# A change to a kernel

A Trainium2 kernel in raw Bass. Each change is traced through the code before it is run; then its result is given, and at the end why.

## The inputs

The reference program's inputs, by name, type and shape:

~~~text
L0_attn_X: float32 [1, 2048, 256]
L0_attn_ln_g: float32 [256]
L0_attn_ln_b: float32 [256]
L0_attn_Wq: float32 [256, 256]
L0_attn_bq: float32 [256]
L0_attn_Wk: float32 [256, 256]
L0_attn_bk: float32 [256]
L0_attn_Wv: float32 [256, 256]
L0_attn_bv: float32 [256]
L0_attn_Wo: float32 [256, 256]
L0_attn_bo: float32 [256]
L0_ffn_SU_ug: float32 [256]
L0_ffn_SU_dp: float32 [1024]
L0_ffn_Wscale_ug: float32 [2048]
L0_ffn_Wscale_dp: float32 [256]
L0_ffn_W_up: float32 [1024, 256]
L0_ffn_W_gate: float32 [1024, 256]
L0_ffn_W_down: float32 [256, 1024]
~~~

## The kernel

This version passes the check below. Parts that the changes do not touch are left out, as marked.

~~~python
import concourse.bass as bass
from concourse import mybir
from contextlib import ExitStack
SEQ, D, HEADS, INTER = 2048, 256, 16, 1024
P = 128
DH = D // HEADS
TILES = SEQ // P
BW = 512
BLOCKS = SEQ // BW
TPB = BW // P
DC = D // P
IC = INTER // P
HG = 4
GROUPS = HEADS // HG
EPS = 1e-5
NEG = -1.0e30
LOWEST = -3.0e38
Q_SLOTS = (0, 0, 0, 1, 1, 2)
K_SLOTS = (0, 1, 2, 0, 1, 0)
ROWS = len(Q_SLOTS) * DH
MROWS = 3
NSLOT = 2 + BLOCKS - 1
PRING = 4
AVLAG = 2
C_G, C_B, C_BQ, C_BK, C_SUG, C_SDP, C_WUG, C_WDP = 0, 2, 4, 6, 8, 10, 18, 34
NCOLS = 36
LEAD = 10
MAX_TILES = ([10], [11, 12, 13], [14, 15], list(range(LEAD)))
def max_jobs(i):
    full, rem = divmod(i, TPB)
    jobs = [("diag", (0, 1, 2, 3), i * P, P, 0)]
    per = BW // (rem * P) if rem else 0
    for h in range(0, HG, per) if rem else ():
        jobs.append(("part", tuple(range(h, h + per)), full * BW, rem * P, 1))
    for f in range(full):
        for h in range(HG):
            jobs.append(("part", (h,), f * BW, BW, 2 + f))
    return jobs
def tile_steps(i):
    steps = [("max", i, k) for k in range(len(max_jobs(i)))]
    if i % TPB == TPB - 1:
        steps.append(("rowmax", i // TPB))
    return steps
def group_steps(last):
    steps, waiting = [], []
    pend_T, pend_norm = None, None
    for b in range(BLOCKS):
        work = []
        for i in MAX_TILES[b]:
# ... lines 50 to 57 left out
            work += more
        units = TPB * (b + 1)
        tail = 0
        if b == BLOCKS - 1 and not last:
            tail = len(tile_steps(LEAD - 1)) + len(tile_steps(LEAD - 2))
        body = len(work) - tail
        at = 0
        for j in range(units):
            steps.append(("exp", b, j))
            upto = body * (j + 1) // units
            steps += work[at:upto]
            at = upto
# ... lines 70 to 91 left out
def first_steps():
    steps, pend = [], None
    for i in range(LEAD):
        steps += tile_steps(i)
        if pend is not None:
            steps.append(("rowmaxT", pend))
            pend = None
        if i % TPB == TPB - 1:
            pend = i // TPB
    return steps
FIRST = first_steps()
FIRST_MAX = sum(s[0] == "max" for s in FIRST)
FIRST_RM = sum(s[0] == "rowmax" for s in FIRST)
GROUP_MAX = sum(len(max_jobs(i)) for i in range(TILES))
GROUP_UNITS = sum(TPB * (b + 1) for b in range(BLOCKS))
assert GROUP_MAX % 2 == 0 and GROUP_UNITS % PRING == 0
def unit_no(b, j):
    return sum(TPB * (x + 1) for x in range(b)) + j
def diag_no(b, j):
    return TPB * b + (j - TPB * b) + 1
def build(nc, X, ln_g, ln_b, Wq, bq, Wk, bk, Wv, bv, Wo, bo, SU_ug, SU_dp, Ws_ug, Ws_dp,
          W_up, W_gate, W_down, had, out):
    f32, bf16, f32r = mybir.dt.float32, mybir.dt.bfloat16, mybir.dt.float32r
    ALU = mybir.AluOpType
    ACT = mybir.ActivationFunctionType
    AX = mybir.AxisListType
# ... lines 118 to 120 left out
    with ctx:
        sem_of = {}
        def sem(name):
            sem_of[name] = ctx.enter_context(nc.semaphore(name))
            return sem_of[name]
        size = {f32: 4, f32r: 4, bf16: 2}
        top = [(nc.sbuf_base + 63) // 64 * 64]
        def area(nbytes):
            at = top[0]
            top[0] += (nbytes + 63) // 64 * 64
            return at
        def put(name, shape, dt, at=None):
            n = size[dt]
            for s in shape[1:]:
                n *= s
            if at is None:
                at = area(n)
            return nc.alloc_sbuf_tensor_at(name, shape, dt, offset=at), at + n
        def sb(name, shape, dt):
            return put(name, shape, dt)[0]
# ... lines 141 to 164 left out
        QA, _ = put("QA", [P, 2, HG, SEQ], bf16, a_ops)
        KA, _ = put("KA", [P, 2, HG, SEQ], bf16, a_ops + 2 * HG * SEQ * 2)
        a_v = area(TILES * D * 4)
        V, _ = put("V", [P, TILES, D], f32, a_v)
        a_vg = area(TILES * HG * 32 * 4)
        VG, _ = put("VG", [P, TILES, HG, 32], f32, a_vg)
        a_pr = area(PRING * HG * BW * 4)
        PR, _ = put("PR", [P, PRING, HG, BW], f32, a_pr)
# ... lines 173 to 175 left out
        O, _ = put("O", [P, TILES, D], f32, a_o)
        WUG = sb("WUG", [P, 2 * IC * D], f32)
        WD = sb("WD", [P, IC * D], f32)
# ... lines 179 to 188 left out
        WT, _ = put("WT", [P, DC, 2 * INTER], f32, a_pr)
        WDx, _ = put("WDx", [P, DC, INTER], f32, a_pr + 16384)
        WDT, _ = put("WDT", [P, IC, D], f32, a_pr)
# ... lines 192 to 201 left out
        UGl, n = put("UGl", [P, DC, 2 * INTER], f32r, n)
        Dh, n = put("Dh", [P, IC, D], f32r, a_v)
        Dl, n = put("Dl", [P, IC, D], f32r, n)
        OTh, n = put("OTh", [P, DC, BW], f32r, a_vg)
        OTl, n = put("OTl", [P, DC, BW], f32r, n)
# ... lines 207 to 214 left out
        psS = ctx.enter_context(nc.psum_tensor("psS", [P, 2, BW], f32))
        psT = ctx.enter_context(nc.psum_tensor("psT", [P, 4, BW], f32))
        psA = ctx.enter_context(nc.psum_tensor("psA", [P, BW], f32))
        psM = ctx.enter_context(nc.psum_tensor("psM", [P, BW], f32))
        psMb = psM[:, :].bitcast(bf16)
        scr = nc.dram_tensor("scr", (2, 3, D, SEQ), bf16, kind="Internal").ap()
# ... lines 221 to 241 left out
        mrows_in = [sem(f"mrows_in{i}") for i in range(2)]
        scores, probs, masked, av_done, av_out = (sem(n) for n in
            ("scores", "probs", "masked", "av_done", "av_out"))
        avT_done, recip_ready, norm_done = sem("avT_done"), sem("recip_ready"), sem("norm_done")
        xre_in, wo_in, xb_ready, wsplit_hi, wsplit = (sem(n) for n in
            ("xre_in", "wo_in", "xb_ready", "wsplit_hi", "wsplit"))
        oT, oT_hi, oT_split, o_proj, x1_ready = (sem(n) for n in
            ("oT", "oT_hi", "oT_split", "o_proj", "x1_ready"))
        var2, rstd2, xh2_ready, x2T, x2_hi, x2_split = (sem(n) for n in
            ("var2", "rstd2", "xh2_ready", "x2T", "x2_hi", "x2_split"))
        ug_mm, silu_ready, h_ready, h_hi, h_split, down_k, y_ready, y_out = (sem(n) for n in
            ("ug_mm", "silu_ready", "h_ready", "h_hi", "h_split", "down_k", "y_ready", "y_out"))
        block = ctx.enter_context(nc.Block())
        def at(t, par, *rest):
            v = t[rest[0], ds(par, 1), rest[1], rest[2]]
            return v.rearrange("p a n -> p (a n)")
        QK_ROUNDS = [(b, w, half) for b in range(BLOCKS) for w in range(2) for half in range(DC)]
        def down_bank(t):
            return (psS[:, 0, 0:D], psS[:, 1, 0:D], psA[:, 0:D], psM[:, 0:D])[t]
        @block.sync
        def _(sp):
            x_t = X.rearrange("a (t p) f -> p (a t) f", p=P)
            for b in range(BLOCKS):
                sp.dma_start(xin[:, b * TPB:(b + 1) * TPB, :],
                             x_t[:, b * TPB:(b + 1) * TPB, :]).then_inc(x_in[b], 16)
                if b == 0:
                    for c, v in ((C_G, ln_g), (C_B, ln_b), (C_BQ, bq), (C_BK, bk), (C_SUG, SU_ug),
                                 (C_SDP, SU_dp), (C_WUG, Ws_ug), (C_WDP, Ws_dp)):
                        v = v.rearrange("(c p) -> c p", p=P)
                        sp.dma_start(rows[c:c + v.shape[0], :], v).then_inc(rows_in, 16)
            for w, src in enumerate((Wq, Wk, Wv)):
                sp.dma_start(wa_raw[:, w, :, :], src.rearrange("(c p) n -> p c n", p=P)).then_inc(wa_in, 16)
            for dst, src in ((bv_all, bv), (bo_all, bo)):
                sp.dma_start(dst[:, :], src.rearrange("(a n) -> a n", a=1).to_broadcast([P, D]))\
                  .then_inc(bias_in, 16)
            sp.dma_start(hadp[:, :], had).then_inc(had_in, 16)
            for n, src in enumerate((W_up, W_gate)):
                sp.dma_start(wug_raw[:, n * IC:(n + 1) * IC, :],
                             src.rearrange("(t o) f -> o t f", o=P)).then_inc(wffn_in, 16)
            sp.dma_start(wd_raw, W_down.rearrange("(c o) i -> o c i", o=P)).then_inc(wffn_in, 16)
            for r, (b, w, half) in enumerate(QK_ROUNDS):
                sp.wait_ge(parts_ready, r + 1)
                sp.dma_start(scr[w, :, half * P:(half + 1) * P, b * BW:(b + 1) * BW]
                             .rearrange("s f n -> f s n"), parts[:, r % 3, :, :]).then_inc(scr_out[r % 3], 16)
            for i in range(3):
                sp.wait_ge(scr_out[i], 16 * len(QK_ROUNDS[i::3]))
            def load_group(g):
                for w, (dst, slots) in enumerate(((QA, Q_SLOTS), (KA, K_SLOTS))):
                    for s, part in enumerate(slots):
                        src = scr[w, part, ds(g * (HG * DH), HG * DH), :].rearrange("(h d) n -> d h n", d=DH)
                        sp.dma_start(dst[s * DH:(s + 1) * DH, ds(g % 2, 1), :, :]
                                     .rearrange("d a h n -> d (a h) n"), src).then_inc(ops_in, 16)
            def store_max(g, b, n):
                sp.wait_ge(mrows_ready, n + 1)
                for h in range(HG):
                    dst = QA[ROWS:ROWS + MROWS, ds(g % 2, 1), h, b * BW:(b + 1) * BW]\
                        .rearrange("m a (t q) -> m (a t) q", t=TPB)
                    sp.dma_start(dst, mrows[h * MROWS * TPB:(h + 1) * MROWS * TPB, b % 2, :])\
                      .then_inc(mrows_in[b % 2], 16)
            load_group(0)
            for s in FIRST:
                if s[0] == "rowmaxT":
                    store_max(0, s[1], s[1])
            def group(g, last):
                if not last:
                    sp.wait_ge(av_done, g * GROUP_UNITS)
                    sp.wait_ge(ops_in, (g + 1) * (16 * 12))
                    load_group(g + 1)
                n = 0
                for s in group_steps(last):
                    if s[0] == "rowmaxT":
                        nxt = s[1] * TPB + TPB - 1 < LEAD
                        store_max(g + 1 if nxt else g, s[1], g * BLOCKS + FIRST_RM + n)
                        n += 1
            with sp.Fori(0, GROUPS - 1) as g:
                group(g, False)
            group(GROUPS - 1, True)
            sp.wait_ge(av_done, GROUPS * GROUP_UNITS)
            sp.dma_start(X1[:, :, :], x_t).then_inc(xre_in, 16)
            sp.dma_start(wo_raw[:, :, :], Wo.rearrange("(c p) n -> p c n", p=P)).then_inc(wo_in, 16)
            out_t = out.rearrange("a (t p) f -> p (a t) f", p=P)
            with sp.Fori(0, BLOCKS) as b:
                sp.wait_ge(y_ready, b * TPB + TPB)
                sp.dma_start(out_t[:, ds(b * TPB, TPB), :], yst[:, :, :]).then_inc(y_out, 16)
            sp.wait_ge(y_out, 16 * BLOCKS)
        @block.gpsimd
        def _(pool):
            chain = [0]
            def link(ins):
                chain[0] += 1
                ins.then_inc(pool_link, 1)
                pool.wait_ge(pool_link, chain[0])
            nc.gpsimd.memset(halves[:, :], -0.5).then_inc(halves_ready, 1)
            nc.gpsimd.memset(identf[:, :], 0.0)
# ... lines 336 to 345 left out
            def power(n):
                pool.wait_ge(var_ready, n + 1)
                nc.gpsimd.tensor_tensor(out=rstd[:, n, :], in0=var_eps[:, n, :], in1=halves[:, :],
                                        op=ALU.pow).then_inc(rstd_ready, 1)
            pool.wait_ge(wa_in, 48)
            link(nc.gpsimd.tensor_copy(WAh[:, :, :, :], wa_raw[:, :, :, :]))
            link(nc.gpsimd.tensor_tensor(out=WAl[:, :, :, :], in0=wa_raw[:, :, :, :],
# ... lines 353 to 355 left out
            power(1)
            pool.wait_ge(rstd_ready, 2)
            nc.gpsimd.memset(KA[ROWS:ROWS + MROWS, :, :, :], 1.0).then_inc(consts_ready, 1)
            pool.wait_ge(consts_ready, 5)
            pool.wait_ge(had_in, 16)
            nc.gpsimd.tensor_scalar(hadm[:, :], hadp[:, :], -1.0, None, ALU.mult).then_inc(hadm_ready, 1)
            for r in range(len(QK_ROUNDS)):
                pool.wait_ge(rest_ready, r + 1)
                link(nc.gpsimd.tensor_copy(parts[:, r % 3, 1, :], part_rest[:, r % 2, :]))
                nc.gpsimd.tensor_tensor(out=parts[:, r % 3, 2, :], in0=part_rest[:, r % 2, :],
                                        in1=parts[:, r % 3, 1, :], op=ALU.subtract).then_inc(parts_ready, 1)
            pool.wait_ge(wffn_in, 48)
            pool.wait_ge(cols_ready, 1)
            for c in range(DC):
                link(nc.gpsimd.tensor_scalar(wd_raw[:, c, :], wd_raw[:, c, :], cols[:, C_WDP + c:C_WDP + c + 1],
# ... lines 371 to 383 left out
            def load_vg(g, c):
                src = V[:, c * TPB:(c + 1) * TPB, ds(g * (HG * DH), HG * DH)]\
                    .rearrange("p t (h d) -> p t h d", d=DH)
                nc.gpsimd.tensor_copy(VG[:, c * TPB:(c + 1) * TPB, :, 0:DH], src).then_inc(vg_ready, 1)
            pool.wait_ge(v_ready, TILES // 2)
            pool.wait_ge(v_proj, TILES // 2)
            for c in range(BLOCKS):
                load_vg(0, c)
            def split_max(b, n):
                pool.wait_ge(rowmax_ready, n + 1)
                if not (isinstance(n, int) and n < 2):
                    pool.wait_ge(mrowsT, n - 1)
                pool.sem_inc(pool_waited, 1)
                k = b % 2
                part = [mparts[:, k, :, m, :] for m in range(MROWS)]
# ... lines 399 to 401 left out
                for i, (o, a, minus) in enumerate(steps):
                    if minus is None:
                        ins = nc.gpsimd.tensor_copy(o, a)
                    else:
                        ins = nc.gpsimd.tensor_tensor(out=o, in0=a, in1=minus, op=ALU.subtract)
                    if i < 3:
                        ins.then_inc(pool_link, 1)
                        pool.wait_ge(pool_link, n * 3 + chain[0] + i + 1)
                        pool.sem_inc(pool_waited, 1)
                    else:
                        ins.then_inc(mparts_ready, 1)
            for s in FIRST:
                if s[0] == "rowmax":
                    split_max(s[1], s[1])
            def group(g, last):
                n = 0
                units = g * GROUP_UNITS
                for s in group_steps(last):
                    if s[0] == "rowmax":
                        split_max(s[1], g * BLOCKS + FIRST_RM + n)
                        n += 1
                    elif s[0] == "exp" and s[2] >= TPB * s[1]:
                        _, b, j = s
                        u = unit_no(b, j)
                        off = (j - TPB * b) * P
                        pool.wait_ge(probs, (units + u) * 2 + 2)
                        pool.sem_inc(pool_waited, 1)
                        v = PR[:, u % PRING, :, off:off + P]
                        nc.gpsimd.affine_select(out=v, in_=v, compare_op=ALU.is_ge, fill=0.0, base=0,
                                                pattern=[[0, HG], [1, P]], channel_multiplier=-1)\
                            .then_inc(masked, 1)
                    elif s[0] == "av" and s[1] == BLOCKS - 1 and s[2] % TPB == TPB - 1 and not last:
                        pool.wait_ge(av_done, units + unit_no(s[1], s[2]) + 1)
                        pool.sem_inc(pool_waited, 1)
                        load_vg(g + 1, s[2] // TPB)
            with pool.Fori(0, GROUPS - 1) as g:
                group(g, False)
            group(GROUPS - 1, True)
            pool.wait_ge(xre_in, 16)
            for b in range(BLOCKS):
                v = X1[:, b * TPB:(b + 1) * TPB, :]
                nc.gpsimd.tensor_tensor(out=v, in0=v, in1=bo_all[:, :].unsqueeze(1).to_broadcast([P, TPB, D]),
                                        op=ALU.add).then_inc(xb_ready, 1)
            for b in range(BLOCKS):
                k = b * TPB
                pool.wait_ge(var2, b + 1)
                nc.gpsimd.tensor_tensor(out=rstd[:, 0, k:k + TPB], in0=var_eps[:, 0, k:k + TPB],
                                        in1=halves[:, k:k + TPB], op=ALU.pow).then_inc(rstd2, 1)
        @block.scalar
        def _(act):
            act.wait_ge(cols_ready, 1)
            def norm_x(b):
                for c in range(DC):
                    n = b * DC + c
                    act.wait_ge(xT, n + 1)
                    if n >= 2:
                        act.wait_ge(xsplit, n - 1)
                    nc.scalar.activation(xnf[:, n % 2, :], psS[:, n % 2, :], ACT.Identity,
                                         bias=cols[:, C_B + c:C_B + c + 1],
                                         scale=cols[:, C_G + c:C_G + c + 1]).then_inc(xnf_ready, 1)
# ... lines 462 to 501 left out
            def max_rows(b, n, before):
                act.wait_ge(mrowsT, n + 1)
                act.wait_ge(mrows_in[b % 2], before * (16 * HG))
                nc.scalar.activation(mrows[:, b % 2, :], psMb[0:MROWS * HG * TPB, 0:P], ACT.Copy)\
                    .then_inc(mrows_ready, 1)
# ... lines 507 to 509 left out
            def group(g, last):
                units = g * GROUP_UNITS
                n = 0
                for s in group_steps(last):
                    if s[0] == "rowmaxT":
                        max_rows(s[1], g * BLOCKS + FIRST_RM + n, g * (BLOCKS // 2) + (FIRST_RM + n) // 2)
                        n += 1
                    elif s[0] == "exp":
                        _, b, j = s
                        u = unit_no(b, j)
                        off = max(j - TPB * b, 0) * P
                        for pair in range(2):
                            act.wait_ge(scores, (units + u) * 2 + pair + 1)
                            if pair == 0:
                                act.wait_ge(av_done, units + u + first_free(g, u))
                            nc.scalar.activation(PR[:, u % PRING, 2 * pair:2 * pair + 2, off:BW],
                                                 psT[:, 2 * pair:2 * pair + 2, off:BW], ACT.Exp,
                                                 scale=float(DH) ** -0.5).then_inc(probs, 1)
                    elif s[0] == "avout":
                        b = s[1]
                        act.wait_ge(av_done, units + unit_no(b, TPB * (b + 1) - 1) + 1)
                        if b >= 2:
                            act.wait_ge(avT_done, g * BLOCKS + b - 1)
                        else:
                            act.wait_ge(avT_done, g * BLOCKS)
                        nc.scalar.activation(avT[:, b % 2, :], psA[:, :], ACT.Copy).then_inc(av_out, 1)
            def first_free(g, u):
                return 1 - PRING if u >= PRING else -u
            with act.Fori(0, GROUPS - 1) as g:
                group(g, False)
            group(GROUPS - 1, True)
            act.wait_ge(av_done, GROUPS * GROUP_UNITS)
            act.wait_ge(wo_in, 16)
            nc.scalar.activation(Woh[:, :, :], wo_raw[:, :, :], ACT.Copy).then_inc(wsplit_hi, 1)
            def hi_from_psum(full, done, n, dst, bank):
                act.wait_ge(full, n + 1)
                nc.scalar.activation(dst, bank, ACT.Copy).then_inc(done, 1)
            def split_big(k):
                if k < 2:
                    nc.scalar.activation(UGh[:, k, :], wug[:, k, :], ACT.Copy).then_inc(wsplit_hi, 1)
                else:
                    nc.scalar.activation(Dh[:, :, :], wd, ACT.Copy).then_inc(wsplit_hi, 1)
            def attn_out(b):
                for c in range(DC):
                    n = b * DC + c
                    act.wait_ge(oT, n + 1)
                    if b >= 1:
                        act.wait_ge(o_proj, 2 * b)
                    nc.scalar.activation(OTh[:, c, :], psS[:, c, :], ACT.Copy).then_inc(oT_hi, 1)
            def norm2(b):
                for c in range(DC):
                    n = b * DC + c
                    act.wait_ge(x2T, n + 1)
                    nc.scalar.activation(X2h[:, c, b * BW:(b + 1) * BW], psT[:, 2 + c, :], ACT.Copy)\
                        .then_inc(x2_hi, 1)
# ... lines 565 to 569 left out
                    norm2(b - 1)
            norm2(BLOCKS - 1)
            with act.Fori(0, BLOCKS) as b:
                for k in range(IC):
                    act.wait_ge(ug_mm, b * IC + k + 1)
                    if k >= 2:
                        act.wait_ge(h_ready, b * IC + k - 1)
                    else:
                        act.wait_ge(h_ready, b * IC + 0)
                    nc.scalar.activation(sg[:, k % 2, :], psT[:, 2 * (k % 2), :], ACT.Silu,
                                         scale=cols[:, C_WUG + IC + k:C_WUG + IC + k + 1])\
                        .then_inc(silu_ready, 1)
                    act.wait_ge(h_ready, b * IC + k + 1)
                    if k >= 4:
                        act.wait_ge(down_k, b * IC + k - 3)
                    else:
                        act.wait_ge(down_k, b * IC)
                    nc.scalar.activation(Hh[:, k % 4, :], hf[:, k % 2, :], ACT.Copy).then_inc(h_hi, 1)
        @block.vector
        def _(dve):
            chain = [0]
            def link(ins):
                chain[0] += 1
                ins.then_inc(dve_link, 1)
                dve.wait_ge(dve_link, chain[0])
            for b in range(BLOCKS):
                dve.wait_ge(x_in[b], 16)
# ... lines 597 to 614 left out
            def scale_x(b):
                for t in range(b * TPB, (b + 1) * TPB):
                    nc.vector.tensor_scalar(xin[:, t, :], xin[:, t, :], lnscale[:, t:t + 1],
                                            lnshift[:, t:t + 1], ALU.mult, ALU.add).then_inc(xh_ready, 1)
            def split_x(b):
                for c in range(DC):
                    n = b * DC + c
                    dve.wait_ge(xnf_ready, n + 1)
                    if b >= 2:
                        dve.wait_ge(v_proj, 2 * (b - 1))
                    link(nc.vector.tensor_copy(XTh[:, b % 2, c, :], xnf[:, n % 2, :]))
                    nc.vector.tensor_tensor(out=XTl[:, b % 2, c, :], in0=xnf[:, n % 2, :],
                                            in1=XTh[:, b % 2, c, :].bitcast(f32),
                                            op=ALU.subtract).then_inc(xsplit, 1)
# ... lines 629 to 654 left out
            def reduce_bank(i, k, n, bank):
                _, heads, _, width, slot = max_jobs(i)[k]
                dve.wait_ge(max_scores, n + 1)
                nc.vector.tensor_reduce(pmax[:, (i // TPB) % 2, i % TPB, heads[0]:heads[-1] + 1, slot],
                                        psS[:, bank, 0:len(heads) * width]
                                        .rearrange("p (h n) -> p h n", n=width),
                                        axis=AX.X, op=ALU.max).then_inc(max_done, 1)
            def block_max(b, banks, n):
                dve.wait_ge(max_done, banks)
                if not (isinstance(n, int) and n < 2):
                    dve.wait_ge(mparts_ready, n - 1)
                nc.vector.tensor_reduce(negmax[:, b % 2, :].rearrange("p (h t) -> p t h", t=TPB),
                                        pmax[:, b % 2, :, :, 0:2 + b],
                                        axis=AX.X, op=ALU.max, negate=True).then_inc(rowmax_ready, 1)
# ... lines 669 to 675 left out
            def group(g, last):
                n = m = 0
                for s in group_steps(last):
                    if s[0] == "max":
                        reduce_bank(s[1], s[2], g * GROUP_MAX + FIRST_MAX + n, (FIRST_MAX + n) % 2)
                        n += 1
                    elif s[0] == "rowmax":
                        block_max(s[1], g * GROUP_MAX + FIRST_MAX + n, g * BLOCKS + FIRST_RM + m)
                        m += 1
                    elif s[0] == "norm":
                        b = s[1]
                        dve.wait_ge(avT_done, g * BLOCKS + b + 1)
                        v = psM[:, :].rearrange("p (t h n) -> p t h n", t=TPB, h=HG)
                        nc.vector.reciprocal(recip[:, b % 2, :].rearrange("p (t h) -> p t h", t=TPB),
                                             v[:, :, :, DH]).then_inc(recip_ready, 1)
                        dve.wait_ge(recip_ready, g * BLOCKS + b + 1)
                        o = O[:, b * TPB:(b + 1) * TPB, ds(g * (HG * DH), HG * DH)]\
                            .rearrange("p t (h d) -> p t h d", d=DH)
                        r = recip[:, b % 2, :].rearrange("p (t h) -> p t h", t=TPB)\
                            .unsqueeze(3).to_broadcast([P, TPB, HG, DH])
                        nc.vector.tensor_tensor(out=o, in0=v[:, :, :, 0:DH], in1=r,
                                                op=ALU.mult).then_inc(norm_done, 1)
            with dve.Fori(0, GROUPS - 1) as g:
                group(g, False)
            group(GROUPS - 1, True)
            dve.wait_ge(wsplit_hi, 1)
            nc.vector.tensor_tensor(out=Wol[:, :, :], in0=wo_raw[:, :, :], in1=Woh[:, :, :].bitcast(f32),
                                    op=ALU.subtract).then_inc(wsplit, 1)
            def split_big(k):
                dve.wait_ge(wsplit_hi, k + 2)
                if k < 2:
                    nc.vector.tensor_tensor(out=UGl[:, k, :], in0=wug[:, k, :], in1=UGh[:, k, :].bitcast(f32),
                                            op=ALU.subtract).then_inc(wsplit, 1)
                else:
                    nc.vector.tensor_tensor(out=Dl[:, :, :], in0=wd, in1=Dh[:, :, :].bitcast(f32),
                                            op=ALU.subtract).then_inc(wsplit, 1)
            def attn_out(b):
                for c in range(DC):
                    dve.wait_ge(oT_hi, b * DC + c + 1)
                    nc.vector.tensor_tensor(out=OTl[:, c, :], in0=psS[:, c, :], in1=OTh[:, c, :].bitcast(f32),
                                            op=ALU.subtract).then_inc(oT_split, 1)
# ... lines 717 to 749 left out
            def split_x2(b):
                for c in range(DC):
                    dve.wait_ge(x2_hi, b * DC + c + 1)
                    v = slice(b * BW, (b + 1) * BW)
                    nc.vector.tensor_tensor(out=X2l[:, c, v], in0=psT[:, 2 + c, :],
                                            in1=X2h[:, c, v].bitcast(f32),
                                            op=ALU.subtract).then_inc(x2_split, 1)
# ... lines 757 to 763 left out
                    split_x2(b - 1)
            split_x2(BLOCKS - 1)
            with dve.Fori(0, BLOCKS) as b:
                for k in range(IC):
                    dve.wait_ge(silu_ready, b * IC + k + 1)
                    if k >= 2:
                        dve.wait_ge(h_hi, b * IC + k - 1)
                    else:
                        dve.wait_ge(h_hi, b * IC)
                    nc.vector.scalar_tensor_tensor(out=hf[:, k % 2, :], in0=psT[:, 2 * (k % 2) + 1, :],
                                                   scalar=cols[:, C_WUG + k:C_WUG + k + 1],
                                                   in1=sg[:, k % 2, :], op0=ALU.mult,
                                                   op1=ALU.mult).then_inc(h_ready, 1)
                    dve.wait_ge(h_hi, b * IC + k + 1)
                    nc.vector.tensor_tensor(out=Hl[:, k % 4, :], in0=hf[:, k % 2, :],
                                            in1=Hh[:, k % 4, :].bitcast(f32),
                                            op=ALU.subtract).then_inc(h_split, 1)
                dve.wait_ge(y_out, b * 16)
                dve.wait_ge(down_k, b * IC + IC)
                for t in range(TPB):
                    nc.vector.tensor_tensor(out=yst[:, t, :], in0=down_bank(t),
                                            in1=X1[:, ds(b * TPB + t, 1), :].rearrange("p a n -> p (a n)"),
                                            op=ALU.add).then_inc(y_ready, 1)
        @block.tensor
        def _(pe):
            pe.wait_ge(consts_ready, 2)
            pe.wait_ge(rows_in, 16 * 8)
            nc.tensor.transpose(psM[:, 0:NCOLS], rows[:, :], identf[0:NCOLS, 0:NCOLS]).then_inc(rowsT, 1)
            def transpose_x(b):
                pe.wait_ge(xh_ready, TPB * (b + 1))
                for c in range(DC):
                    n = b * DC + c
                    if n >= 2:
                        pe.wait_ge(xnf_ready, n - 1)
                    for t in range(TPB):
                        last = nc.tensor.transpose(psS[:, n % 2, t * P:(t + 1) * P],
                                                   xin[:, b * TPB + t, c * P:(c + 1) * P], identf[:, :])
                    last.then_inc(xT, 1)
            def hilo(bank, lh, ll, rh, rl):
                n = len(lh)
                for c in range(n):
                    for m, (a, x) in enumerate(((lh[c], rh[c]), (lh[c], rl[c]), (ll[c], rh[c]))):
                        last = nc.tensor.matmul(bank, a, x, start=(c == 0 and m == 0),
                                                stop=(c == n - 1 and m == 2))
                return last
# ... lines 809 to 839 left out
            def bank_free(n):
                if n >= 4:
                    pe.wait_ge(prep_evac, n - 3)
# ... lines 843 to 878 left out
            def max_bank(i, k, n, bank, par):
# ... lines 880 to 884 left out
                for m, h in enumerate(heads):
                    last = nc.tensor.matmul(psS[:, bank, m * width:(m + 1) * width],
                                            at(QA, par, slice(0, ROWS), h, slice(i * P, (i + 1) * P)),
                                            at(KA, par, slice(0, ROWS), h, slice(k0, k0 + width)),
                                            start=(kind != "diag"),
                                            stop=(kind != "diag" or m == len(heads) - 1))
                last.then_inc(max_scores, 1)
            def max_rows(b, n, norms):
                pe.wait_ge(mparts_ready, n + 1)
                pe.wait_ge(norm_done, norms)
                if not (isinstance(n, int) and n < 1):
                    pe.wait_ge(mrows_ready, n)
                pe.sem_inc(pe_waited, 1)
                nc.tensor.transpose(psMb[0:MROWS * HG * TPB, 0:P],
                                    mparts[:, b % 2, :, :, :].rearrange("p h m t -> p (h m t)"),
                                    identb[:, :]).then_inc(mrowsT, 1)
# ... lines 901 to 910 left out
            def group(g, last):
                units = g * GROUP_UNITS
                par, nxt = pe.snap(g % 2) if not last else g % 2, None
                if not last:
                    nxt = pe.snap((g + 1) % 2)
                n = m = norms = 0
                waited = False
                for s in group_steps(last):
                    if s[0] == "max":
# ... lines 920 to 923 left out
                        max_bank(s[1], s[2], g * GROUP_MAX + FIRST_MAX + n, (FIRST_MAX + n) % 2,
                                 nxt if ahead else par)
                        n += 1
                    elif s[0] == "rowmaxT":
                        max_rows(s[1], g * BLOCKS + FIRST_RM + m, g * BLOCKS + norms)
                        m += 1
                    elif s[0] == "exp":
                        _, b, j = s
                        u = unit_no(b, j)
                        off = max(j - TPB * b, 0) * P
                        if j == 0:
                            pe.wait_ge(mrows_in[b % 2], (g * (BLOCKS // 2) + b // 2 + 1) * (16 * HG))
                        for h in range(HG):
                            if h % 2 == 0:
                                pe.wait_ge(probs, (units + u) * 2 + h // 2 - 1 if u or h
                                           else units * 2)
                            last_mm = nc.tensor.matmul(
                                psT[:, h, off:BW],
                                at(KA, par, slice(0, ROWS + MROWS), h, slice(j * P, (j + 1) * P)),
                                at(QA, par, slice(0, ROWS + MROWS), h, slice(b * BW + off, (b + 1) * BW)),
                                start=True, stop=True)
                            if h % 2 == 1:
                                last_mm.then_inc(scores, 1)
                    elif s[0] == "av":
                        _, b, j = s
                        u = unit_no(b, j)
                        off = max(j - TPB * b, 0) * P
                        if j >= TPB * b:
                            pe.wait_ge(masked, g * TILES + diag_no(b, j))
                        else:
                            pe.wait_ge(probs, (units + u) * 2 + 2)
                        if j == 0:
                            pe.wait_ge(av_out, g * BLOCKS + b)
                        if j == TPB * b:
                            pe.wait_ge(vg_ready, g * BLOCKS + b + 1)
                        for h in range(HG):
                            last_mm = nc.tensor.matmul(psA[32 * h:32 * h + 32, off:BW], VG[:, j, h, :],
                                                       PR[:, u % PRING, h, off:BW],
                                                       start=(j == 0), stop=(j == TPB * (b + 1) - 1))
                        last_mm.then_inc(av_done, 1)
                    elif s[0] == "norm":
                        b = s[1]
                        pe.wait_ge(av_out, g * BLOCKS + b + 1)
                        pe.wait_ge(norm_done, g * BLOCKS + norms)
                        pe.wait_ge(mrows_ready, g * BLOCKS + FIRST_RM + m)
                        for t in range(TPB):
                            last_mm = nc.tensor.transpose(psM[:, t * P:(t + 1) * P],
                                                          avT[:, b % 2, t * P:(t + 1) * P], identf[:, :])
                        last_mm.then_inc(avT_done, 1)
                        norms += 1
            with pe.Fori(0, GROUPS - 1) as g:
                group(g, False)
            group(GROUPS - 1, True)
            pe.wait_ge(norm_done, GROUPS * BLOCKS)
            pe.wait_ge(max_done, FIRST_MAX + GROUP_MAX * GROUPS - FIRST_MAX)
            def transpose_x2(b):
                pe.wait_ge(xh2_ready, b + 1)
                for c in range(DC):
                    if b >= 1:
                        pe.wait_ge(x2_split, DC * (b - 1) + c + 1)
                    for t in range(TPB):
                        last = nc.tensor.transpose(psT[:, 2 + c, t * P:(t + 1) * P],
                                                   xh2[:, b % 2, t, c * P:(c + 1) * P], identf[:, :])
                    last.then_inc(x2T, 1)
            pe.wait_ge(probs, GROUPS * GROUP_UNITS * 2)
            for b in range(BLOCKS):
                for c in range(DC):
                    if b >= 1:
                        pe.wait_ge(oT_split, DC * (b - 1) + c + 1)
                    for t in range(TPB):
                        last = nc.tensor.transpose(psS[:, c, t * P:(t + 1) * P],
# ... lines 995 to 1011 left out
            pe.wait_ge(wsplit, 4)
            with pe.Fori(0, BLOCKS) as b:
                def down(k):
                    pe.wait_ge(h_split, b * IC + k + 1)
                    for t in range(TPB):
                        if k == 0:
                            pe.wait_ge(y_ready, b * TPB)
                        sl = slice(t * P, (t + 1) * P)
                        for m, (a, x) in enumerate(((Hh, Dh), (Hh, Dl), (Hl, Dh))):
                            last = nc.tensor.matmul(down_bank(t), a[:, k % 4, sl], x[:, k, :],
                                                    start=(k == 0 and m == 0),
                                                    stop=(k == IC - 1 and m == 2))
                    last.then_inc(down_k, 1)
                for k in range(IC):
                    if k >= 2:
                        pe.wait_ge(h_ready, b * IC + k - 1)
                    else:
                        pe.wait_ge(h_ready, b * IC)
                    for which in range(2):
                        f = slice((1 - which) * INTER + k * P, (1 - which) * INTER + (k + 1) * P)
                        xs = ds(b * BW, BW)
                        last = hilo(psT[:, 2 * (k % 2) + which, :],
                                    [UGh[:, c, f] for c in range(DC)], [UGl[:, c, f] for c in range(DC)],
                                    [X2h[:, c, xs] for c in range(DC)], [X2l[:, c, xs] for c in range(DC)])
                    last.then_inc(ug_mm, 1)
                    if k >= 2:
                        down(k - 2)
                down(IC - 2)
                down(IC - 1)
_INS = ["L0_attn_X", "L0_attn_ln_g", "L0_attn_ln_b", "L0_attn_Wq", "L0_attn_bq", "L0_attn_Wk",
        "L0_attn_bk", "L0_attn_Wv", "L0_attn_bv", "L0_attn_Wo", "L0_attn_bo", "L0_ffn_SU_ug",
        "L0_ffn_SU_dp", "L0_ffn_Wscale_ug", "L0_ffn_Wscale_dp", "L0_ffn_W_up", "L0_ffn_W_gate",
        "L0_ffn_W_down"]
def kernel(**inputs):
# ... lines 1046 to 1050 left out
    for name in _INS:
        a = np.ascontiguousarray(inputs[name])
        arrays[name] = a
        args.append(nc.dram_tensor(name, a.shape, mybir.dt.from_np(a.dtype), kind="ExternalInput").ap())
# ... lines 1055 to 1058 left out
    args.append(nc.dram_tensor("had", (P, P), mybir.dt.float32, kind="ExternalInput").ap())
    args.append(nc.dram_tensor("out", (1, SEQ, D), mybir.dt.float32, kind="ExternalOutput").ap())
# ... lines 1061 to 1064 left out
~~~

## The check

Each version is built for the chip and then run in the instruction-level simulator with its race detector on. The run must end, and the outputs must be finite and agree with the reference within bounds. A version can fail by a data race, a semaphore race, a deadlock, NaN or inf, wrong values, a read of memory that it has not written, or a refusal by the build. The simulator fills memory that was never written with NaN and refuses most reads of bytes that still belong to an earlier tile.

## Change 1, to the kernel above

~~~diff
--- before.py
+++ after.py
@@ -13,6 +13,7 @@
 HG = 4
 GROUPS = HEADS // HG
 EPS = 1e-5
+START = 1
 NEG = -1.0e30
 LOWEST = -3.0e38
 Q_SLOTS = (0, 0, 0, 1, 1, 2)
@@ -260,6 +261,7 @@
             return (psS[:, 0, 0:D], psS[:, 1, 0:D], psA[:, 0:D], psM[:, 0:D])[t]
         @block.sync
         def _(sp):
+            sp.sem_inc(y_out, START)
             x_t = X.rearrange("a (t p) f -> p (a t) f", p=P)
             for b in range(BLOCKS):
                 sp.dma_start(xin[:, b * TPB:(b + 1) * TPB, :],
@@ -304,7 +306,7 @@
                     store_max(0, s[1], s[1])
             def group(g, last):
                 if not last:
-                    sp.wait_ge(av_done, g * GROUP_UNITS)
+                    sp.wait_ge(av_done, g * GROUP_UNITS + START)
                     sp.wait_ge(ops_in, (g + 1) * (16 * 12))
                     load_group(g + 1)
                 n = 0
@@ -316,14 +318,14 @@
             with sp.Fori(0, GROUPS - 1) as g:
                 group(g, False)
             group(GROUPS - 1, True)
-            sp.wait_ge(av_done, GROUPS * GROUP_UNITS)
+            sp.wait_ge(av_done, GROUPS * GROUP_UNITS + START)
             sp.dma_start(X1[:, :, :], x_t).then_inc(xre_in, 16)
             sp.dma_start(wo_raw[:, :, :], Wo.rearrange("(c p) n -> p c n", p=P)).then_inc(wo_in, 16)
             out_t = out.rearrange("a (t p) f -> p (a t) f", p=P)
             with sp.Fori(0, BLOCKS) as b:
-                sp.wait_ge(y_ready, b * TPB + TPB)
+                sp.wait_ge(y_ready, b * TPB + TPB + START)
                 sp.dma_start(out_t[:, ds(b * TPB, TPB), :], yst[:, :, :]).then_inc(y_out, 16)
-            sp.wait_ge(y_out, 16 * BLOCKS)
+            sp.wait_ge(y_out, 16 * BLOCKS + START)
         @block.gpsimd
         def _(pool):
             chain = [0]
@@ -424,14 +426,14 @@
                         _, b, j = s
                         u = unit_no(b, j)
                         off = (j - TPB * b) * P
-                        pool.wait_ge(probs, (units + u) * 2 + 2)
+                        pool.wait_ge(probs, (units + u) * 2 + 2 + START)
                         pool.sem_inc(pool_waited, 1)
                         v = PR[:, u % PRING, :, off:off + P]
                         nc.gpsimd.affine_select(out=v, in_=v, compare_op=ALU.is_ge, fill=0.0, base=0,
                                                 pattern=[[0, HG], [1, P]], channel_multiplier=-1)\
                             .then_inc(masked, 1)
                     elif s[0] == "av" and s[1] == BLOCKS - 1 and s[2] % TPB == TPB - 1 and not last:
-                        pool.wait_ge(av_done, units + unit_no(s[1], s[2]) + 1)
+                        pool.wait_ge(av_done, units + unit_no(s[1], s[2]) + 1 + START)
                         pool.sem_inc(pool_waited, 1)
                         load_vg(g + 1, s[2] // TPB)
             with pool.Fori(0, GROUPS - 1) as g:
@@ -449,6 +451,8 @@
                                         in1=halves[:, k:k + TPB], op=ALU.pow).then_inc(rstd2, 1)
         @block.scalar
         def _(act):
+            for s in (probs, av_out, h_hi):
+                act.sem_inc(s, START)
             act.wait_ge(cols_ready, 1)
             def norm_x(b):
                 for c in range(DC):
@@ -521,24 +525,24 @@
                         for pair in range(2):
                             act.wait_ge(scores, (units + u) * 2 + pair + 1)
                             if pair == 0:
-                                act.wait_ge(av_done, units + u + first_free(g, u))
+                                act.wait_ge(av_done, units + u + first_free(g, u) + START)
                             nc.scalar.activation(PR[:, u % PRING, 2 * pair:2 * pair + 2, off:BW],
                                                  psT[:, 2 * pair:2 * pair + 2, off:BW], ACT.Exp,
                                                  scale=float(DH) ** -0.5).then_inc(probs, 1)
                     elif s[0] == "avout":
                         b = s[1]
-                        act.wait_ge(av_done, units + unit_no(b, TPB * (b + 1) - 1) + 1)
+                        act.wait_ge(av_done, units + unit_no(b, TPB * (b + 1) - 1) + 1 + START)
                         if b >= 2:
-                            act.wait_ge(avT_done, g * BLOCKS + b - 1)
+                            act.wait_ge(avT_done, g * BLOCKS + b - 1 + START)
                         else:
-                            act.wait_ge(avT_done, g * BLOCKS)
+                            act.wait_ge(avT_done, g * BLOCKS + START)
                         nc.scalar.activation(avT[:, b % 2, :], psA[:, :], ACT.Copy).then_inc(av_out, 1)
             def first_free(g, u):
                 return 1 - PRING if u >= PRING else -u
             with act.Fori(0, GROUPS - 1) as g:
                 group(g, False)
             group(GROUPS - 1, True)
-            act.wait_ge(av_done, GROUPS * GROUP_UNITS)
+            act.wait_ge(av_done, GROUPS * GROUP_UNITS + START)
             act.wait_ge(wo_in, 16)
             nc.scalar.activation(Woh[:, :, :], wo_raw[:, :, :], ACT.Copy).then_inc(wsplit_hi, 1)
             def hi_from_psum(full, done, n, dst, bank):
@@ -573,20 +577,22 @@
                 for k in range(IC):
                     act.wait_ge(ug_mm, b * IC + k + 1)
                     if k >= 2:
-                        act.wait_ge(h_ready, b * IC + k - 1)
+                        act.wait_ge(h_ready, b * IC + k - 1 + START)
                     else:
-                        act.wait_ge(h_ready, b * IC + 0)
+                        act.wait_ge(h_ready, b * IC + 0 + START)
                     nc.scalar.activation(sg[:, k % 2, :], psT[:, 2 * (k % 2), :], ACT.Silu,
                                          scale=cols[:, C_WUG + IC + k:C_WUG + IC + k + 1])\
                         .then_inc(silu_ready, 1)
-                    act.wait_ge(h_ready, b * IC + k + 1)
+                    act.wait_ge(h_ready, b * IC + k + 1 + START)
                     if k >= 4:
-                        act.wait_ge(down_k, b * IC + k - 3)
+                        act.wait_ge(down_k, b * IC + k - 3 + START)
                     else:
-                        act.wait_ge(down_k, b * IC)
+                        act.wait_ge(down_k, b * IC + START)
                     nc.scalar.activation(Hh[:, k % 4, :], hf[:, k % 2, :], ACT.Copy).then_inc(h_hi, 1)
         @block.vector
         def _(dve):
+            for s in (norm_done, h_ready, y_ready):
+                dve.sem_inc(s, START)
             chain = [0]
             def link(ins):
                 chain[0] += 1
@@ -684,7 +690,7 @@
                         m += 1
                     elif s[0] == "norm":
                         b = s[1]
-                        dve.wait_ge(avT_done, g * BLOCKS + b + 1)
+                        dve.wait_ge(avT_done, g * BLOCKS + b + 1 + START)
                         v = psM[:, :].rearrange("p (t h n) -> p t h n", t=TPB, h=HG)
                         nc.vector.reciprocal(recip[:, b % 2, :].rearrange("p (t h) -> p t h", t=TPB),
                                              v[:, :, :, DH]).then_inc(recip_ready, 1)
@@ -767,25 +773,27 @@
                 for k in range(IC):
                     dve.wait_ge(silu_ready, b * IC + k + 1)
                     if k >= 2:
-                        dve.wait_ge(h_hi, b * IC + k - 1)
+                        dve.wait_ge(h_hi, b * IC + k - 1 + START)
                     else:
-                        dve.wait_ge(h_hi, b * IC)
+                        dve.wait_ge(h_hi, b * IC + START)
                     nc.vector.scalar_tensor_tensor(out=hf[:, k % 2, :], in0=psT[:, 2 * (k % 2) + 1, :],
                                                    scalar=cols[:, C_WUG + k:C_WUG + k + 1],
                                                    in1=sg[:, k % 2, :], op0=ALU.mult,
                                                    op1=ALU.mult).then_inc(h_ready, 1)
-                    dve.wait_ge(h_hi, b * IC + k + 1)
+                    dve.wait_ge(h_hi, b * IC + k + 1 + START)
                     nc.vector.tensor_tensor(out=Hl[:, k % 4, :], in0=hf[:, k % 2, :],
                                             in1=Hh[:, k % 4, :].bitcast(f32),
                                             op=ALU.subtract).then_inc(h_split, 1)
-                dve.wait_ge(y_out, b * 16)
-                dve.wait_ge(down_k, b * IC + IC)
+                dve.wait_ge(y_out, b * 16 + START)
+                dve.wait_ge(down_k, b * IC + IC + START)
                 for t in range(TPB):
                     nc.vector.tensor_tensor(out=yst[:, t, :], in0=down_bank(t),
                                             in1=X1[:, ds(b * TPB + t, 1), :].rearrange("p a n -> p (a n)"),
                                             op=ALU.add).then_inc(y_ready, 1)
         @block.tensor
         def _(pe):
+            for s in (av_done, avT_done, down_k):
+                pe.sem_inc(s, START)
             pe.wait_ge(consts_ready, 2)
             pe.wait_ge(rows_in, 16 * 8)
             nc.tensor.transpose(psM[:, 0:NCOLS], rows[:, :], identf[0:NCOLS, 0:NCOLS]).then_inc(rowsT, 1)
@@ -891,7 +899,7 @@
                 last.then_inc(max_scores, 1)
             def max_rows(b, n, norms):
                 pe.wait_ge(mparts_ready, n + 1)
-                pe.wait_ge(norm_done, norms)
+                pe.wait_ge(norm_done, norms + START)
                 if not (isinstance(n, int) and n < 1):
                     pe.wait_ge(mrows_ready, n)
                 pe.sem_inc(pe_waited, 1)
@@ -936,7 +944,7 @@
                         for h in range(HG):
                             if h % 2 == 0:
                                 pe.wait_ge(probs, (units + u) * 2 + h // 2 - 1 if u or h
-                                           else units * 2)
+                                           else units * 2 + START)
                             last_mm = nc.tensor.matmul(
                                 psT[:, h, off:BW],
                                 at(KA, par, slice(0, ROWS + MROWS), h, slice(j * P, (j + 1) * P)),
@@ -951,9 +959,9 @@
                         if j >= TPB * b:
                             pe.wait_ge(masked, g * TILES + diag_no(b, j))
                         else:
-                            pe.wait_ge(probs, (units + u) * 2 + 2)
+                            pe.wait_ge(probs, (units + u) * 2 + 2 + START)
                         if j == 0:
-                            pe.wait_ge(av_out, g * BLOCKS + b)
+                            pe.wait_ge(av_out, g * BLOCKS + b + START)
                         if j == TPB * b:
                             pe.wait_ge(vg_ready, g * BLOCKS + b + 1)
                         for h in range(HG):
@@ -963,8 +971,8 @@
                         last_mm.then_inc(av_done, 1)
                     elif s[0] == "norm":
                         b = s[1]
-                        pe.wait_ge(av_out, g * BLOCKS + b + 1)
-                        pe.wait_ge(norm_done, g * BLOCKS + norms)
+                        pe.wait_ge(av_out, g * BLOCKS + b + 1 + START)
+                        pe.wait_ge(norm_done, g * BLOCKS + norms + START)
                         pe.wait_ge(mrows_ready, g * BLOCKS + FIRST_RM + m)
                         for t in range(TPB):
                             last_mm = nc.tensor.transpose(psM[:, t * P:(t + 1) * P],
@@ -974,7 +982,7 @@
             with pe.Fori(0, GROUPS - 1) as g:
                 group(g, False)
             group(GROUPS - 1, True)
-            pe.wait_ge(norm_done, GROUPS * BLOCKS)
+            pe.wait_ge(norm_done, GROUPS * BLOCKS + START)
             pe.wait_ge(max_done, FIRST_MAX + GROUP_MAX * GROUPS - FIRST_MAX)
             def transpose_x2(b):
                 pe.wait_ge(xh2_ready, b + 1)
@@ -985,7 +993,7 @@
                         last = nc.tensor.transpose(psT[:, 2 + c, t * P:(t + 1) * P],
                                                    xh2[:, b % 2, t, c * P:(c + 1) * P], identf[:, :])
                     last.then_inc(x2T, 1)
-            pe.wait_ge(probs, GROUPS * GROUP_UNITS * 2)
+            pe.wait_ge(probs, GROUPS * GROUP_UNITS * 2 + START)
             for b in range(BLOCKS):
                 for c in range(DC):
                     if b >= 1:
@@ -1015,7 +1023,7 @@
                     pe.wait_ge(h_split, b * IC + k + 1)
                     for t in range(TPB):
                         if k == 0:
-                            pe.wait_ge(y_ready, b * TPB)
+                            pe.wait_ge(y_ready, b * TPB + START)
                         sl = slice(t * P, (t + 1) * P)
                         for m, (a, x) in enumerate(((Hh, Dh), (Hh, Dl), (Hl, Dh))):
                             last = nc.tensor.matmul(down_bank(t), a[:, k % 4, sl], x[:, k, :],
@@ -1024,9 +1032,9 @@
                     last.then_inc(down_k, 1)
                 for k in range(IC):
                     if k >= 2:
-                        pe.wait_ge(h_ready, b * IC + k - 1)
+                        pe.wait_ge(h_ready, b * IC + k - 1 + START)
                     else:
-                        pe.wait_ge(h_ready, b * IC)
+                        pe.wait_ge(h_ready, b * IC + START)
                     for which in range(2):
                         f = slice((1 - which) * INTER + k * P, (1 - which) * INTER + (k + 1) * P)
                         xs = ds(b * BW, BW)
~~~

### Trace

**Step 1. The diff in order.**
- `START = 1` is a new constant.
- sync: `sp.sem_inc(y_out, START)` is added. Waits on `av_done` (group start, end of attention), `y_ready` and `y_out` rise by START.
- gpsimd: the `probs` wait before `affine_select` on PR and the `av_done` wait before `load_vg` rise.
- scalar: `probs`, `av_out` and `h_hi` are pre-incremented. Waits on `av_done` (three), `avT_done` (two), `h_ready` (three) and `down_k` (two) rise.
- vector: `norm_done`, `h_ready` and `y_ready` are pre-incremented. Waits on `avT_done`, `h_hi` (three), `y_out` and `down_k` rise.
- tensor: `av_done`, `avT_done` and `down_k` are pre-incremented. Waits on `norm_done` (three), `probs` (exp, av, final), `av_out` (two), `y_ready` and `h_ready` (two) rise.
- No buffer, shape, bank or operand changes.

**Step 2. Constants.** SEQ=2048, BW=512, P=128, so BLOCKS=4, TPB=4, IC=8, GROUPS=4. GROUP_UNITS = 4+8+12+16 = 40.

**Step 3. `y_out`.** It begins at 1 and each store adds 16. Vector waits `b * 16 + START`: 1 at b=0, 17 at b=1, 49 at b=3, which is zero, one and three stores finished. The final sync wait is 64+1 = 65. Can the extra one combine with a partial DMA count? At b=1 the value 17 needs all 16 of store 0, and store 1 is issued only after `y_ready` reaches 4+4+1 = 9, which needs Vector past that wait. The early one therefore fills in for nothing.

**Step 4. `av_done`.** It begins at 1 from the tensor queue, and each "av" adds 1. The sync wait at g=0 is `g * GROUP_UNITS + START` = 1, met by the pre-increment, as zero units were needed. At g=2 it is 81, meaning 80 units. The end wait is 161. For scalar, `units + u + first_free(g, u) + START` gives, at u=0, units+1; at u=5, units+5-3+1 = units+3, meaning two units, so unit 1, the earlier tenant of slot 5%4=1, is done. "avout" at b=0 waits units+3+1+1, four units. The gpsimd reload at j=3 of b=3 waits units+27+1+1. All printed waits carry the shift.

**Step 5. `avT_done`, `av_out`, `norm_done`.** Vector "norm" waits g*4+b+2, which is b+1 real transposes. Scalar's two branches are g*4+b (for b≥2, with START folded in) and g*4+1. The tensor `av_out` waits are g*4+b+1 at j=0 and g*4+b+2 in "norm". `norm_done` in `max_rows` is norms+1. In the first phase, whose calls are partly left out, Vector's pre-increment stands at the head of its stream, ahead of everything it waits for. No cycle appears there.

**Step 6. FFN counters.** `h_ready` starts at 1. Scalar at b=0 waits 1 for k=0 and 1 and 2 for k=2, and before the Hh copy it waits k+2. Tensor waits 1 for k=0 and 8 for b=0, k=7, i.e. 7 - 1 + 1 with 6 real results. Its k=2 wait of 2 means one real product, which frees banks 0 and 1 of psT. `h_hi` and `down_k` shift alike: Vector's end wait at b=3 is 24+8+1 = 33. `y_ready` is b*4+1 on tensor and b*4+5 on sync. These keep their meaning.

**Step 7. `probs` outside the exp matmul.** Scalar adds 1 per pair, two per unit, over a base of 1. The gpsimd wait is (units+u)*2+3, which is both pairs of unit u. The "av" wait off the diagonal is the same. The final tensor wait is 320+1. These hold.

**Step 8. `probs` before the exp matmul.** The lines now read:

`pe.wait_ge(probs, (units + u) * 2 + h // 2 - 1 if u or h`
`else units * 2 + START)`

Does START reach both branches? A conditional expression binds looser than `+`, so the expression is `A if (u or h) else (units * 2 + START)`. START is added only for u=0, h=0. The first branch is `(units + u) * 2 + h // 2 - 1`, unshifted, while `probs` is one higher than the number of activations done.

**Step 9. What the first branch must protect.** The matmul writes `psT[:, h, off:BW]`; each unit reuses the same four banks, with pair 0 in banks 0–1 and pair 1 in banks 2–3. The reader is `nc.scalar.activation(PR[...], psT[:, 2 * pair:2 * pair + 2, off:BW], ACT.Exp ...).then_inc(probs, 1)`. Pair h//2 of unit u-1 is real activation number (units+u-1)*2 + h//2 + 1 = (units+u)*2 + h//2 - 1. With the base of 1, the needed threshold is one greater than that written.

**Step 10. Trips by hand.**
- g=0, u=0: h=0 waits 1, met; h=2 waits 0, met. The banks have no prior exp reader, so nothing is lost.
- g=0, u=1 (b=0, j=1, off=128), h=0: the threshold is 2-1 = 1. `probs` is already 1 from `act.sem_inc`. Tensor may write psT banks 0 and 1, columns 128:512, with no activation of unit 0 finished. Scalar's pair 0 of unit 0 reads banks 0–1, columns 0:512.
- u=1, h=2: the threshold is 2, i.e. pair 0 only; banks 2–3 are written while pair 1 of unit 0 may still be reading them.
- Middle, g=1, u=20, h=0: the threshold is 119, 118 real; pair 0 of the previous unit is number 119 and is not covered.
- Last, g=3, u=39, h=2: the threshold is 318, 317 real; pair 1 of unit 38 is number 318.
- At u=0 of a later group, h=0 waits units*2+1, every activation of the earlier group, so h=2 of that unit is covered.

**Step 11. Does another wait order the same pair?** Scalar waits `scores` before reading, which orders the read after the write of unit u-1, not before the write of unit u. The `mrows_in` wait applies only at j=0 and concerns row data. An "av" step waits on `probs` or `masked` for its own unit; `AVLAG = 2` suggests a lagging unit, but the placing of those steps in `group_steps` is partly left out. For u=1 to be covered, "av" of unit 0 would have to stand between the two exp steps. Interleaved "max" steps work on psS with Vector and say nothing about Scalar's exp. In the printed code nothing between them waits on the previous unit's exp.

**Step 12. Consequence.** The matmul with `start=True` overwrites bank data that the exp activation reads on the same partitions. The Trainium skill's PSUM page says TensorE writing and ScalarE reading one bank and quadrant at once is a collision, not arbitrated, with wrong data. Values could also go wrong, but the unordered write and read come first. No wait becomes unreachable, as this threshold is too low, not too high.

**Step 13. Added increments.** Each `sem_inc` sits at the head of the queue that later issues the instructions incrementing that semaphore, so the base comes ahead of them; the waits that carry the shift are met by one definite count. No operand or memory growth follows.

**Step 14. Weighing.** One fault is found: the START that binds only to the else branch, leaving the psT reuse wait one activation short for almost every unit. It is met first at g=0, u=1, h=0. The forecast is a data race on psT between the tensor matmul and the scalar exp.

Verdict before the run: it fails with a data race (chance of passing: 3 in 100).

### Result

The version failed with a data race.

~~~text
PsumBankConflict: PSUM bank conflict (core 0): PE WRITE(psT) and the earlier Activation READ(psT) both use PSUM bank 2, partitions 0-31, and nothing orders them: the earlier instruction is Activation instruction #55 and engine PE is only synchronized with Activation instructions through #53.
Prior Instruction I-1529 : ACT Activation wait:S[av_done]>=R[Activation_tmp_1526] out=[dt.float32@PR_76_set:[[8192, 128], [1, 1024]]] in=[dt.float32@psT_set:[[2048, 128], [1, 1024]], 0, 0.25, 0] func=ActivationFunctionType.Exp  update:S[probs]++1
Current Instruction I-5648 :  PE Matmult out=[dt.float32@psT_set+128:[[2048, 128], [1, 384]]] in=[dt.bfloat16@QA_72_set:R[PE_tmp_5636][[16384, 99], [1, 384]], dt.bfloat16@KA_73_set:R[PE_tmp_5646][[16384, 99], [1, 128]]] start_tensor_calc=True stop_tensor_calc=True tile_size=(128, 128) tile_position=(0, 0) 
~~~

## Trying a fix

Step 8, with step 10's trip u=1, h=0: the PE write is psT column 128, width 384; Activation #55 still reads that bank and PE is synchronized only through #53. `START` must reach both branches, so the conditional needs parentheses. No other printed wait lacks it.

~~~diff
--- before.py
+++ after.py
@@ -944,6 +944,6 @@
                         for h in range(HG):
                             if h % 2 == 0:
-                                pe.wait_ge(probs, (units + u) * 2 + h // 2 - 1 if u or h
-                                           else units * 2 + START)
+                                pe.wait_ge(probs, ((units + u) * 2 + h // 2 - 1 if u or h
+                                           else units * 2) + START)
                             last_mm = nc.tensor.matmul(
                                 psT[:, h, off:BW],
~~~

With the parentheses, u=1 waits for `probs` at 2 and then 3, so each pair of unit 0 is read before its psT banks are rewritten. At u=0 both pairs wait for `units * 2 + START`, which the earlier units and the pre-increment supply, so no deadlock arises. The remaining risk is a wait on a shifted semaphore in a left-out line, or a later race that this one hid; the printed waits all carry the shift. Chance of passing: 93 in 100.

The patched version passed the check.

The run confirms that the parentheses cure the race and that no left-out wait needed a mend to pass; the patched version was not run on a chip. They restore the order that the original had and add none beyond it, so neither overlap nor any part of the change is given up. Adding `+ START` to the first arm as well would serve equally.

## Why change 1 failed

The rule comes from Python's grammar and the code's counting: a conditional expression binds looser than `+`, and a threshold keeps its meaning only if it rises with the starting count. Before the change `probs` began at 0, so a wait for 1 meant one finished Exp. A chip would be exposed too: the PSUM page says that such a collision raises an error and corrupts the read; an early overwrite also loses scores (not run).

The trace in hindsight. The forecast was right, and for the right cause. Step 8 decided it by binding the conditional expression correctly, and the u=1, h=0 trip of step 10 fits the reported pair.

One number is false. Step 6 says that Tensor waits "8 for b=0, k=7"; `b * IC + k - 1 + START` gives 7, with 6 real results as it then says. Step 5's "b+1 real transposes" holds only at g=0; in general it is g*4 + b + 1.

Step 11 rested on the left-out placing of "av" steps in `group_steps`. The result settles that doubt: nothing ordered the reported pair. The trace named no second fault, and the patched version passed with this one wait mended.

To carry over. When a semaphore is given a nonzero starting count, recompute every wait on it, and where the threshold is a Python conditional expression, check which arm the added offset binds to.
